# A change to a kernel

A Trainium2 kernel in raw Bass. Each change is traced through the code before it is run; then its result is given, and at the end why.

## The inputs

From the reference program:

~~~python
kernel_name = 'mk_gnn_preln_d2_gnn_r64_ad88f1'
~~~

The reference program's inputs, by name, type and shape:

~~~text
x: float32 [100000, 128]
src: int32 [125000]
dst: int32 [125000]
L0_gnn_W1: float32 [256, 128]
L0_gnn_b1: float32 [128]
L0_gnn_W2: float32 [128, 128]
L0_gnn_b2: float32 [128]
L1_gnn_W_in: float32 [128, 128]
L1_gnn_b_in: float32 [128]
L1_gnn_W_out: float32 [128, 128]
L1_gnn_b_out: float32 [128]
L1_gnn_w_ih: float32 [384, 256]
L1_gnn_w_hh: float32 [384, 128]
L1_gnn_b_ih: float32 [384]
L1_gnn_b_hh: float32 [384]
~~~

## The kernel

This version passes the check below. Parts that the changes do not touch are left out, as marked.

~~~python
from contextlib import ExitStack
import concourse.bass as bass
from concourse import mybir
P = 128
D = 128
# ... lines 6 to 11 stand in the diff
F32 = mybir.dt.float32
F16 = mybir.dt.float16
BF16 = mybir.dt.bfloat16
I32 = mybir.dt.int32
ALU = mybir.AluOpType
ACT = mybir.ActivationFunctionType
AX = mybir.AxisListType.X
RMAX = bass.bass_isa.ReduceOp.max
def sizes(n_nodes, n_edges):
# ... lines 21 to 27 stand in the diff
        self.i, self.c = i, c
        self.peeled = isinstance(i, int)
    @property
    def t(self):
        return self.i * UN + self.c
    def past(self, back):
        return not self.peeled or self.t >= back
    def slot(self, depth, back=0):
        return (self.c - back) % depth
    def count(self, per=1, back=0):
        return (self.i * UN + (self.c - back + 1)) * per
# ... lines 39 to 56 stand in the diff
    TMAX = P * TC
    PAD_KEY = 2 * n_nodes
    NO_LIST = float(1 << 20)
    lists = [nc.dram_tensor(f"lists_{by}", ((CHUNKS + 1) * P, 4), F16, kind="Internal").ap() for by in ("dst", "src")]
    step_dram = nc.dram_tensor("step_dram", (3, TMAX), I32, kind="Internal").ap()
    stepf_dram = nc.dram_tensor("stepf_dram", (3, TMAX), F32, kind="Internal").ap()
    x1_dram = nc.dram_tensor("x1_dram", ((G + 1) * GROUP, D), F32, kind="Internal").ap()
    h1_dram = nc.dram_tensor("h1_dram", ((G + 1) * GROUP, D), F32, kind="Internal").ap()
    ctx = ExitStack()
    with ctx:
        def sb(name, shape, dt):
            return ctx.enter_context(nc.sbuf_tensor(name, shape, dt))
        def ps(name, shape, dt=F32):
            return ctx.enter_context(nc.psum_tensor(name, shape, dt))
        def sem(name):
            return ctx.enter_context(nc.semaphore(name))
        ones_f = sb("ones_f", [P, P], F32)
        ones_b = sb("ones_b", [P, P], BF16)
        ident_f = sb("ident_f", [P, P], F32)
        before = sb("before", [P, P], BF16)
# ... lines 77 to 81 left out
        looped = sb("looped", [P, 1], F32)
        rounds_i = sb("rounds_i", [P, 1], I32)
        n_turns = sb("n_turns", [P, 1], I32)
        with ExitStack() as prep:
            def tb(name, shape, dt):
                return prep.enter_context(nc.sbuf_tensor(name, shape, dt))
# ... lines 88 to 106 left out
            kept_i = tb("kept_i", [P, 8], I32)
            B = tb("B", [P, 4, G], BF16)
# ... lines 109 to 125 left out
            rank_ps = [prep.enter_context(nc.psum_tensor(f"rank_ps{k}", [P, 512], F32)) for k in range(2)]
# ... lines 127 to 175 left out
            def _(pool):
# ... lines 177 to 190 left out
                nc.gpsimd.affine_select(out=ident_f[:, :], in_=ident_f[:, :], compare_op=ALU.not_equal, fill=1.0,
                                        base=0, pattern=[[-1, P]], channel_multiplier=1).then_inc(s_const, 1)
# ... lines 193 to 232 left out
                        pe.wait_ge(sems["onehot"], i * N + n + 1)
# ... lines 234 to 254 left out
            def _(v):
                done = [0]
                def link(ins):
                    done[0] += 1
                    ins.then_inc(s_v, 1)
                    v.wait_ge(s_v, done[0])
# ... lines 261 to 318 left out
                def rank(sems, chain):
                    N = 2 * U * 2
                    PER = 9
                    def onehot(n, i):
# ... lines 323 to 325 left out
                        V.tensor_scalar(B[:, n % 4, :], iota_g[:, :], kb8[:, h, k, u:u + 1], None, ALU.is_equal).then_inc(sems["onehot"], 1)
# ... lines 327 to 361 left out
                def counts():
                    link(V.tensor_copy(nb_f[:, 0, :], rank_ps[0][:, 0:G]))
                    link(V.tensor_copy(nb_f[:, 1, :], rank_ps[1][:, 0:G]))
                    link(V.tensor_scalar(nb_i[:, :, :], nb_f[:, :, :], float(P - 1), None, ALU.add))
                    link(V.tensor_scalar(nb_i[:, :, :], nb_i[:, :, :], 7, None, ALU.arith_shift_right))
                    link(V.tensor_copy(nb_f[:, :, :], nb_i[:, :, :]))
                    link(V.tensor_tensor(chunks[:, :], nb_f[:, 0, :], nb_f[:, 1, :], ALU.max))
                    link(V.tensor_scalar(chunks[:, :], chunks[:, :], 1.0, None, ALU.max))
                    link(V.tensor_reduce(red[:, 4:5], chunks[:, :], AX, ALU.max))
# ... lines 371 to 374 left out
                V.tensor_copy(kept_i[:, 2:3], red[:, 4:5]).then_inc(s_rmax, 1)
# ... lines 376 to 389 left out
                link(V.tensor_scalar(tf[:, 0, :], tt[:, 0, :], float(GROUP), -1.0, ALU.mult, ALU.add))
                link(V.tensor_scalar(tf[:, 1, :], tt[:, 2, :], 0.0, None, ALU.is_gt))
                link(V.tensor_scalar(tf[:, 2, :], tt[:, 2, :], 0.0, -BIG, ALU.is_le, ALU.mult))
                link(V.scalar_tensor_tensor(out=tt[:, 6, :], in0=tt[:, 2, :], scalar=float(G), in1=tt[:, 0, :], op0=ALU.mult, op1=ALU.add))
                link(V.tensor_scalar(tt[:, 7, :], tt[:, 0, :], float(G - 1), None, ALU.is_gt))
                link(V.tensor_scalar(tt[:, 2, :], tt[:, 6, :], -1.0, float(CHUNKS), ALU.mult, ALU.add))
                link(V.tensor_tensor(tt[:, 2, :], tt[:, 2, :], tt[:, 7, :], ALU.mult))
                link(V.tensor_tensor(tt[:, 6, :], tt[:, 6, :], tt[:, 2, :], ALU.add))
                link(V.tensor_copy(ti[:, 0, :], tt[:, 4, :]))
                link(V.tensor_copy(rounds_i[:, :], red[:, 4:5]))
# ... lines 400 to 406 stand in the diff
def layer_max(nc, env):
    G, TMAX, n_nodes, weights, lists = (env[k] for k in ("G", "TMAX", "n_nodes", "weights", "lists"))
# ... lines 409 to 415 stand in the diff
        def ps(name, shape, dt=F32):
            return ctx.enter_context(nc.psum_tensor(name, shape, dt))
        def sem(name):
            return env["ctx"].enter_context(nc.semaphore(name))
        w1a = sb("w1a", [P, D])
        w1b = sb("w1b", [P, D])
        w2 = sb("w2", [P, D])
# ... lines 423 to 428 left out
        looped_i = sb("looped_i", [P, 1], I32)
        step_row = sb("step_row", [1, 2, TMAX], I32)
        step_f = sb("step_f", [P, 3, TMAX])
        ones_h = sb("ones_h", [P, P], F16)
# ... lines 433 to 435 left out
        iota_loc = sb("iota_loc", [P, TILES, P], BF16)
        iota_locf = sb("iota_locf", [P, TILES, P])
        ent = sb("ent", [P, 4, 4], F16)
# ... lines 439 to 445 left out
        idx = sb("idx", [P, 4, 2], I32)
# ... lines 447 to 457 left out
        hT = sb("hT", [P, 2, GROUP])
# ... lines 459 to 462 left out
        part = sb("part", [P, 2, 3, D], BF16)
        rest = sb("rest", [P, 2, D])
        onehot = sb("onehot", [P, 2, GROUP], BF16)
# ... lines 466 to 477 left out
        ps_t = ps("ps_t", [P, 512])
# ... lines 479 to 483 left out
        ps_o = ps("ps_o", [P, 512])
        names = ("weights const prep rep key rank pe dp sorted srt idx bn mv std rs h diff tn te hT hidep hide msge "
                 "scan scT hi r1 mid lo oh self t3 ext t1 t2 cont O x1 bn1 mv1 std1 rs1 h1 raw carry go").split()
        S = {n: sem(f"a_{n}") for n in names}
        d_ent, d_x, d_gat = ([sem(f"a_{n}{q}") for q in range(4)] for n in ("ent_in", "x_in", "gathered"))
# ... lines 489 to 492 left out
        def after(eng, name, st, per=1, back=0):
            if st.past(back):
                eng.wait_ge(S[name], st.count(per, back))
        def landed(eng, sems, st, back=0, per=16):
            if st.past(back):
                eng.wait_ge(sems[st.slot(len(sems), back)], st.landed(len(sems), back, per))
        @block.sync
        def _(sp):
            for tile, src in ((w1a, weights["W1"][0:D, :]), (w1b, weights["W1"][D:2 * D, :]), (w2, weights["W2"]),
                              (b1, weights["b1"].rearrange("(p o) -> p o", o=1)), (b2, weights["b2"].rearrange("(p o) -> p o", o=1))):
                sp.dma_start(tile[:, :], src).then_inc(S["weights"], 16)
            sp.dma_start(step_row[:, :, :], step_dram[0:2, :].rearrange("(o k) t -> o k t", o=1)).then_inc(S["weights"], 16)
            sp.dma_start(step_f[:, :, :], stepf_dram.rearrange("(o k) t -> o k t", o=1).broadcast_to([P, 3, TMAX])).then_inc(S["weights"], 16)
            sp.wait_ge(S["weights"], 7 * 16)
            turns = turns_of(sp)
            def entries_in(st):
                chunk = sp.value_load(step_row[0:1, 1, bass.ds(st.t, 1)], min_val=0, max_val=env["CHUNKS"])
                after(sp, "sorted", st, back=4)
                sp.dma_start(ent[:, st.slot(4), :], lists[0][bass.ds(chunk * P, P), :]).then_inc(d_ent[st.slot(4)], 16)
            def x_in(st):
                base = sp.value_load(step_row[0:1, 0, bass.ds(st.t, 1)], min_val=0, max_val=NPAD - GROUP)
                after(sp, "x1", st, back=UN)
                sp.dma_start(x3[:, st.slot(UN), :, :],
                             x[bass.ds(base, GROUP), :].rearrange("(p t) d -> p t d", t=TILES)).then_inc(d_x[st.slot(4)], 16)
            def rows_out(st):
                base = sp.value_load(step_row[0:1, 0, bass.ds(st.t, 1)], min_val=0, max_val=NPAD - GROUP)
                for name, sems, tile, dram in (("x1", d_x1, x1s, x1_dram), ("h1", d_h1, h1s, h1_dram)):
                    after(sp, name, st, per=1 if name == "x1" else 3)
                    landed(sp, sems, st, back=1)
                    sp.dma_start(dram[bass.ds(base, GROUP), :].rearrange("(p t) d -> p (t d)", t=TILES),
# ... lines 523 to 529 stand in the diff
            G_ = nc.gpsimd
            G_.iota(iota_n[:, :], pattern=[[1, P + 2]], base=-1, channel_multiplier=0, allow_small_or_imprecise_dtypes=True).then_inc(S["const"], 1)
            G_.iota(iota_locf[:, :, :], pattern=[[1, TILES], [TILES, P]], base=1, channel_multiplier=0,
                    allow_small_or_imprecise_dtypes=True).then_inc(S["const"], 1)
            G_.memset(ones_h[:, :], 1.0).then_inc(S["const"], 1)
            G_.memset(eps[:, :], EPS).then_inc(S["const"], 1)
            G_.memset(minus_big[:, :], -BIG).then_inc(S["const"], 1)
            G_.memset(half_before[:, :], -0.5).then_inc(S["const"], 1)
            G_.memset(resT[:, :, :], 0.0).then_inc(S["const"], 1)
            pool.wait_ge(S["const"], 7)
            G_.affine_select(out=half_before[:, :], in_=half_before[:, :], compare_op=ALU.is_gt, fill=0.0, base=0,
                             pattern=[[-1, P]], channel_multiplier=1).then_inc(S["const"], 1)
            G_.affine_select(out=ident_h[:, :], in_=ones_h[:, :], compare_op=ALU.is_equal, fill=0.0, base=0,
                             pattern=[[-1, P]], channel_multiplier=1).then_inc(S["const"], 1)
            turns = turns_of(pool)
            def gather(st):
                after(pool, "idx", st, per=3)
                after(pool, "h", st, per=5, back=4)
                pool.sem_inc(S["go"], 1)
# ... lines 549 to 556 left out
            def low_part(st):
# ... lines 558 to 562 left out
        def _(act):
            A = nc.scalar
            turns = turns_of(act)
# ... lines 566 to 572 left out
            def normalize(st):
# ... lines 574 to 576 left out
                for q in range(5):
                    rows = x3[:, st.slot(UN), q, :] if q < 3 else xg[:, st.slot(4), q - 3, :]
                    A.activation(h[:, st.slot(2), q, :], rows, ACT.Relu, bias=nm[:, st.slot(4), q:q + 1],
                                 scale=rs[:, st.slot(4), q:q + 1]).then_inc(S["h"], 1)
            def columns(st):
# ... lines 582 to 595 left out
            def high_part(st):
# ... lines 597 to 619 left out
        def _(pe):
            T = nc.tensor
            turns = turns_of(pe)
# ... lines 623 to 638 left out
            def turn_rows(st):
                after(pe, "h", st, per=5)
                after(pe, "hT", st, per=2, back=1)
                for q in range(3):
                    mm = T.transpose(ps_t[:, q * P:(q + 1) * P], h[:, st.slot(2), q, :], ident_f[:, :])
# ... lines 644 to 685 left out
        def _(v):
            V = nc.vector
            done = [0]
            def link(ins):
                done[0] += 1
                ins.then_inc(S["prep"], 1)
                v.wait_ge(S["prep"], done[0])
# ... lines 693 to 697 left out
            turns = turns_of(v)
            rounds = v.value_load(rounds_i[0:1, 0:1], min_val=1, max_val=env["ROUNDS"])
            has_loops = v.value_load(looped_i[0:1, 0:1], min_val=0, max_val=1)
# ... lines 701 to 716 left out
            def row_numbers(st):
# ... lines 718 to 734 left out
            def statistics(st):
# ... lines 736 to 739 left out
                for q in range(5):
                    rows = x3[:, st.slot(UN), q, :] if q < 3 else xg[:, st.slot(4), q - 3, :]
# ... lines 742 to 744 left out
                v.sem_inc(S["go"], 1)
# ... lines 746 to 777 left out
                v.sem_inc(S["go"], 1)
# ... lines 779 to 784 left out
            def add_x(st):
# ... lines 786 to 789 left out
                v.sem_inc(S["go"], 1)
                with v.If(has_loops > 0):
                    V.tensor_tensor(x1s[:, st.slot(4), :], x_rows, ps_o[:, 0:GROUP], ALU.add).then_inc(S["x1"], 1)
                with v.Else():
                    after(v, "x1", st, back=1)
                    V.tensor_scalar(raw[:, 0, :], ps_o[:, 0:GROUP], -BIG / 2, None, ALU.is_gt).then_inc(S["raw"], 1)
                    v.wait_ge(S["raw"], st.count(2) - 1)
                    V.tensor_tensor(raw[:, 1, :], ps_o[:, 0:GROUP], raw[:, 0, :], ALU.mult).then_inc(S["raw"], 1)
                    v.wait_ge(S["raw"], st.count(2))
# ... lines 799 to 801 left out
                for q in range(3):
                    V.bn_stats(stats1[:, st.slot(2), q, :], x1s[:, st.slot(4), q * D:(q + 1) * D]).then_inc(S["bn1"], 1)
                after(v, "bn1", st, per=3)
                after(v, "std1", st, back=2)
                v.sem_inc(S["go"], 1)
                for q in range(3):
                    V.bn_aggr(mv1[:, st.slot(2), q, :], stats1[:, st.slot(2), q, :]).then_inc(S["mv1"], 1)
            def scales1(st):
                after(v, "std1", st)
                after(v, "h1", st, per=3, back=2)
                V.reciprocal(rs1[:, st.slot(2), :], std1[:, st.slot(2), :]).then_inc(S["rs1"], 1)
                v.wait_ge(S["rs1"], st.count(2) - 1)
                V.scalar_tensor_tensor(out=nm1[:, st.slot(2), :], in0=mv1[:, st.slot(2), :, 0], scalar=-1.0, in1=rs1[:, st.slot(2), :],
                                       op0=ALU.mult, op1=ALU.mult).then_inc(S["rs1"], 1)
            loop(v, turns, [(11, add_x), (12, scales1), (6, scales), (3, row_numbers), (2, rank_edges), (1, repeat_places), (5, statistics),
                            (8, remainder), (8, one_hot), (7, run_maximum), (9, add_absence)])
def layer_gru(nc, env):
    G, TMAX, weights, lists, out = (env[k] for k in ("G", "TMAX", "weights", "lists", "out"))
    x1_dram, h1_dram, step_dram, stepf_dram = (env[k] for k in ("x1_dram", "h1_dram", "step_dram", "stepf_dram"))
# ... lines 821 to 827 stand in the diff
        def ps(name):
            return ctx.enter_context(nc.psum_tensor("gp_" + name, [P, 512], F32))
        w_in = sb("w_in", [P, D])
        w_out = sb("w_out", [P, D])
        w_ih = sb("w_ih", [P, 3, 2 * D])
        w_hh = sb("w_hh", [P, 3, D])
        w_ihT = sb("w_ihT", [P, 2, H3])
        lhs = sb("lhs", [P, 3, H3])
        b_side = sb("b_side", [P, 2])
        b_ih = sb("b_ih", [P, 3])
        b_hh = sb("b_hh", [P, 3])
# ... lines 839 to 868 stand in the diff
        pre = sb("pre", [P, 2, GROUP])
        n = sb("n", [P, 4, GROUP])
        d = sb("d", [P, 2, GROUP])
# ... lines 872 to 880 stand in the diff
        block = ctx.enter_context(nc.Block())
        N_LOADS = 6 + 6 + 2
        def turns_of(eng):
            return eng.value_load(n_turns[0:1, 0:1], min_val=1, max_val=max_turns)
        def after(eng, name, st, per=1, back=0):
            if st.past(back):
                eng.wait_ge(S[name], st.count(per, back))
        def landed(eng, sems, st, back=0, per=16):
            if st.past(back):
                eng.wait_ge(sems[st.slot(len(sems), back)], st.landed(len(sems), back, per))
        @block.sync
        def _(sp):
            def load(tile, src):
                sp.dma_start(tile, src).then_inc(S["weights"], 16)
# ... lines 895 to 900 left out
            for tile, name in ((b_ih, "b_ih"), (b_hh, "b_hh")):
                for g in range(3):
                    load(tile[:, g:g + 1], weights[name][g * D:(g + 1) * D].rearrange("(p o) -> p o", o=1))
            load(step_row[:, :, :], step_dram[0:2, :].rearrange("(o k) t -> o k t", o=1))
            load(step_f[:, :, :], stepf_dram.rearrange("(o k) t -> o k t", o=1).broadcast_to([P, 3, TMAX]))
            sp.wait_ge(S["weights"], N_LOADS * 16)
            turns = turns_of(sp)
            def base_of(st):
                return sp.value_load(step_row[0:1, 0, bass.ds(st.t, 1)], min_val=0, max_val=NPAD - GROUP)
            def group_rows(dram, base):
# ... lines 911 to 924 stand in the diff
                sp.dma_start(x_rows[:, st.slot(4), :], group_rows(x1_dram, base)).then_inc(d_x[st.slot(4)], 16)
            def rows_out(st):
                base = base_of(st)
# ... lines 928 to 935 stand in the diff
            G_ = nc.gpsimd
# ... lines 937 to 946 stand in the diff
                after(pool, "low", st, back=4)
                pool.sem_inc(S["go"], 1)
                for k in range(2):
                    G_.indirect_dma_start(out=rows[:, st.slot(4), k, :], out_offset=None, in_=h1_dram[:, :],
                                          in_offset=bass.IndirectOffsetOnAxis(ap=idx[:, st.slot(4), k:k + 1], axis=0)
# ... lines 952 to 1005 stand in the diff
                after(act, "rh", st, back=2)
                A.activation(r[:, st.slot(2), :], ps_r[:, 0:GROUP], ACT.Sigmoid, bias=b_gate[:, 0:1]).then_inc(S["r"], 1)
            def update_gate(st):
                after(act, "zg", st)
                after(act, "e", st, back=4)
                A.activation(z[:, st.slot(4), :], ps_z[:, 0:GROUP], ACT.Sigmoid, bias=b_gate[:, 1:2]).then_inc(S["z"], 1)
            def candidate(st):
                after(act, "pre", st)
                after(act, "f", st, back=4)
                after(act, "d", st, back=4)
# ... lines 1016 to 1024 stand in the diff
            pe.wait_ge(S["weights"], N_LOADS * 16)
            for g in range(3):
                for side in range(2):
                    T.transpose((ps_r, ps_z)[side][:, g * D:(g + 1) * D], w_ih[:, g, side * D:(side + 1) * D], ident_f[:, :])
# ... lines 1029 to 1082 stand in the diff
                    gate(ps_r, 0, (0, 1, 2), "rg", False)
                    gate(ps_nh, 2, (2,), "nhg", False)
# ... lines 1085 to 1091 stand in the diff
                    gate(ps_ni, 2, (0, 1), "nig", True)
            def turn_out(st):
                after(pe, "f", st)
                after(pe, "out", st, back=1)
# ... lines 1096 to 1102 stand in the diff
            done = [0]
            def link(ins):
                done[0] += 1
                ins.then_inc(S["prep"], 1)
# ... lines 1107 to 1122 stand in the diff
            link(V.tensor_tensor(b_gate[:, 0:2], c_sum[:, 0:2], b_hh[:, 0:2], ALU.add))
            link(V.tensor_copy(b_gate[:, 2:3], c_sum[:, 2:3]))
# ... lines 1125 to 1188 stand in the diff
                V.tensor_tensor(f[:, st.slot(2), :], n[:, st.slot(4), :], e[:, st.slot(2), :], ALU.add).then_inc(S["f"], 1)
            def add_x(st):
                landed(v, d_x, st)
# ... lines 1192 to 1199 stand in the diff
    groups, cols, _, _ = sizes(n, e)
    x_pad = np.zeros(((groups + 1) * GROUP, D), x.dtype)
    x_pad[:n] = x
    src_pad = np.zeros(P * cols, src.dtype)
    src_pad[:e] = src
# ... lines 1205 to 1207 left out
def kernel(**inputs):
# ... lines 1209 to 1222 left out
    rows = (sizes(n_nodes, n_edges)[0] + 1) * GROUP
# ... lines 1224 to 1227 left out
~~~

## The check

Each version is built for the chip and then run in the instruction-level simulator with its race detector on. The run must end, and the outputs must be finite and agree with the reference within bounds. A version can fail by a data race, a semaphore race, a deadlock, NaN or inf, wrong values, a read of memory that it has not written, or a refusal by the build. The simulator fills memory that was never written with NaN and refuses most reads of bytes that still belong to an earlier tile.

## Change 1, to the kernel above

~~~diff
--- before.py
+++ after.py
@@ -6,6 +6,7 @@
 TILES = 3
 GROUP = TILES * P
 UN = 8
+PEEL = 3
 U = 8
 BIG = 3.0e38
 EPS = 1e-5
@@ -21,7 +22,7 @@
     groups = -(-n_nodes // GROUP)
     cols = -(-n_edges // (P * 2 * U)) * 2 * U
     rounds = -(-n_edges // P)
-    steps = max(2, -(-(groups + 2 * rounds + 2 * UN) // P))
+    steps = max(2, -(-(groups + 2 * rounds + (PEEL + 1) * UN) // P))
     return groups, cols, rounds, steps
 class Step:
     def __init__(self, i, c):
@@ -39,18 +40,18 @@
     def landed(self, turns, back=0, per=16):
         return (self.i * (UN // turns) + ((self.c - back) // turns + 1)) * per
 def loop(eng, turns, stages):
-    for n in range(2 * UN):
+    for n in range(PEEL * UN):
         for lag, stage in stages:
             if n >= lag:
                 stage(Step(0, n - lag))
     with eng.Fori(0, turns) as i:
-        for n in range(2 * UN, 3 * UN):
+        for n in range(PEEL * UN, (PEEL + 1) * UN):
             for lag, stage in stages:
                 stage(Step(i, n - lag))
     for n in range(max(lag for lag, _ in stages)):
         for lag, stage in stages:
             if n < lag:
-                stage(Step(turns, 2 * UN + n - lag))
+                stage(Step(turns, PEEL * UN + n - lag))
 def build(nc, n_nodes, n_edges, x, src, dst, weights, out):
     G, COLS, ROUNDS, TC = sizes(n_nodes, n_edges)
     CHUNKS = ROUNDS * G
@@ -400,7 +401,7 @@
                 link(V.tensor_copy(ti[:, 1, :], tt[:, 6, :]))
                 link(V.tensor_scalar(kept_i[:, 4:5], ends[:, G - 1:G], float(UN), None, ALU.add))
                 link(V.tensor_scalar(kept_i[:, 5:6], kept_i[:, 4:5], 3, None, ALU.arith_shift_right))
-                link(V.tensor_scalar(n_turns[:, 0:1], kept_i[:, 5:6], -2.0, None, ALU.add))
+                link(V.tensor_scalar(n_turns[:, 0:1], kept_i[:, 5:6], -float(PEEL), None, ALU.add))
                 V.memset(ti[:, 2, :], 0).then_inc(s_tab, 1)
         layer_max(nc, locals())
         layer_gru(nc, locals())
@@ -409,7 +410,7 @@
     x, x1_dram, h1_dram, step_dram, stepf_dram = (env[k] for k in ("x", "x1_dram", "h1_dram", "step_dram", "stepf_dram"))
     ones_f, ones_b, ident_f, n_turns, looped, rounds_i = (env[k] for k in ("ones_f", "ones_b", "ident_f", "n_turns", "looped", "rounds_i"))
     NPAD = (G + 1) * GROUP
-    max_turns = TMAX // UN - 2
+    max_turns = TMAX // UN - PEEL
     with ExitStack() as ctx:
         def sb(name, shape, dt=F32):
             return ctx.enter_context(nc.sbuf_tensor(name, shape, dt))
@@ -523,7 +524,7 @@
                                  tile[:, st.slot(4), :]).then_inc(sems[st.slot(2)], 16)
             loop(sp, turns, [(0, entries_in), (4, x_in), (12, rows_out)])
             for sems in (d_x1, d_h1):
-                landed(sp, sems, Step(turns, 2 * UN - 1))
+                landed(sp, sems, Step(turns, PEEL * UN - 1))
                 sp.sem_inc(S["carry"], 1)
         @block.gpsimd
         def _(pool):
@@ -821,7 +822,7 @@
     ones_b, ident_f, n_turns, looped, rounds_i = (env[k] for k in ("ones_b", "ident_f", "n_turns", "looped", "rounds_i"))
     NPAD = (G + 1) * GROUP
     H3 = 3 * D
-    max_turns = TMAX // UN - 2
+    max_turns = TMAX // UN - PEEL
     with ExitStack() as ctx:
         def sb(name, shape, dt=F32):
             return ctx.enter_context(nc.sbuf_tensor("g_" + name, shape, dt))
@@ -839,30 +840,30 @@
         b_gate = sb("b_gate", [P, 4])
         c_gate = sb("c_gate", [P, 2, 3])
         c_sum = sb("c_sum", [P, 3])
-        c_rows = sb("c_rows", [1, 2, H3])
+        c_pick = sb("c_pick", [P, 2, TILES, 2 * TILES])
+        c_rows = sb("c_rows", [2 * TILES, TILES, H3])
         step_row = sb("step_row", [1, 2, TMAX], I32)
         step_f = sb("step_f", [P, 3, TMAX])
         own_part = sb("own_part", [P, TMAX])
         looped_i = sb("looped_i", [P, 1], I32)
         iota_loc = sb("iota_loc", [P, TILES, P])
-        ent = sb("ent", [P, 4, 2, 4], F16)
+        ent = sb("ent", [P, UN, 2, 4], F16)
         idx = sb("idx", [P, 4, 2], I32)
         rows = sb("rows", [P, 4, 2, D])
-        part = sb("part", [P, 2, 2, 2, D], F16)
+        part = sb("part", [P, 4, 2, 2, D], F16)
         onehot = sb("onehot", [P, 2, 2, GROUP], F16)
-        ones_h = sb("ones_h", [P, P], F16)
-        goes_on = sb("goes_on", [P, UN, 1])
-        h_rows = sb("h_rows", [P, 4, TILES, D])
+        ones_h = sb("ones_h", [P, 1], F16)
+        h_rows = sb("h_rows", [P, 4, TILES * D])
         x_rows = sb("x_rows", [P, 4, TILES * D])
-        hT = sb("hT", [P, 4, GROUP])
+        hT = sb("hT", [P, UN, GROUP])
         sums = sb("sums", [P, 2, 2, GROUP])
         fresh = sb("fresh", [P, 2, GROUP])
-        edges = sb("edges", [P, 2, 2, GROUP])
-        total = sb("total", [P, 2, GROUP])
-        count = sb("count", [P, 2, 2, GROUP])
-        none = sb("none", [P, 2, 2, GROUP])
-        share = sb("share", [P, 2, GROUP])
-        mean = sb("mean", [P, 2, 2, GROUP])
+        edges = sb("edges", [P, 2, 2, TILES])
+        count = sb("count", [P, 2, 2, TILES])
+        share = sb("share", [P, 2, 2, TILES])
+        mean = sb("mean", [P, 2, 2 * GROUP + P])
+        mT0 = sb("mT0", [P, 2, GROUP])
+        mT1 = sb("mT1", [P, 2, GROUP + P])
         r = sb("r", [P, 2, GROUP])
         z = sb("z", [P, 4, GROUP])
         rh = sb("rh", [P, 2, GROUP])
@@ -872,9 +873,10 @@
         e = sb("e", [P, 2, GROUP])
         f = sb("f", [P, 2, GROUP])
         out_rows = sb("out_rows", [P, 4, GROUP])
-        ps_s, ps_c, ps_r, ps_z, ps_nh, ps_ni, ps_t, ps_o = (ps(q) for q in ("s", "c", "r", "z", "nh", "ni", "t", "o"))
-        names = ("weights const prep turned wcopy idx high low oh agg0 agg1 sum cnt plus mean tn hT rg zg nhg nig r z rh pre n d e f "
-                 "to out goes total none fresh go share").split()
+        ps_s0, ps_s1, ps_r, ps_z, ps_nh, ps_ni, ps_t, ps_o = (ps(q) for q in ("s0", "s1", "r", "z", "nh", "ni", "t", "o"))
+        ps_s = (ps_s0, ps_s1)
+        names = ("weights const prep turned wcopy idx high low oh agg edges sum fresh count share mean tn tm0 tm1 hT mT0 mT1 "
+                 "rg zg nhg nig r z rh pre n d e f to out go").split()
         S = {q: env["ctx"].enter_context(nc.semaphore(f"g_{q}")) for q in names}
         d_ent, d_gat, d_h, d_x, d_out = ([env["ctx"].enter_context(nc.semaphore(f"g_{q}{k}")) for k in range(depth)]
                                          for q, depth in (("ent_in", 4), ("gathered", 4), ("h_in", 4), ("x_in", 4), ("rows_out", 2)))
@@ -911,14 +913,16 @@
                 return dram[bass.ds(base, GROUP), :].rearrange("(p t) d -> p (t d)", t=TILES)
             def entries_in(st):
                 chunk = sp.value_load(step_row[0:1, 1, bass.ds(st.t, 1)], min_val=0, max_val=env["CHUNKS"])
-                after(sp, "oh", st, per=2, back=4)
+                after(sp, "oh", st, per=2, back=UN)
                 after(sp, "idx", st, back=4)
                 for k in range(2):
-                    sp.dma_start(ent[:, st.slot(4), k, :], lists[k][bass.ds(chunk * P, P), :]).then_inc(d_ent[st.slot(4)], 16)
+                    sp.dma_start(ent[:, st.slot(UN), k, :], lists[k][bass.ds(chunk * P, P), :]).then_inc(d_ent[st.slot(4)], 16)
             def h_in(st):
                 base = base_of(st)
                 after(sp, "tn", st, back=4)
-                sp.dma_start(h_rows[:, st.slot(4), :, :].rearrange("p t d -> p (t d)"), group_rows(h1_dram, base)).then_inc(d_h[st.slot(4)], 16)
+                sp.sem_inc(S["go"], 1)
+                after(sp, "sum", st, per=2, back=4)
+                sp.dma_start(h_rows[:, st.slot(4), :], group_rows(h1_dram, base)).then_inc(d_h[st.slot(4)], 16)
             def x_in(st):
                 base = base_of(st)
                 after(sp, "out", st, back=4)
@@ -928,8 +932,8 @@
                 after(sp, "out", st)
                 landed(sp, d_out, st, back=1)
                 sp.dma_start(group_rows(out, base), out_rows[:, st.slot(4), :]).then_inc(d_out[st.slot(2)], 16)
-            loop(sp, turns, [(0, entries_in), (2, h_in), (7, x_in), (9, rows_out)])
-            landed(sp, d_out, Step(turns, 2 * UN - 1))
+            loop(sp, turns, [(0, entries_in), (5, h_in), (11, x_in), (15, rows_out)])
+            landed(sp, d_out, Step(turns, PEEL * UN - 1))
             sp.sem_inc(S["go"], 1)
         @block.gpsimd
         def _(pool):
@@ -937,10 +941,8 @@
             G_.iota(iota_loc[:, :, :], pattern=[[1, TILES], [TILES, P]], base=1, channel_multiplier=0,
                     allow_small_or_imprecise_dtypes=True).then_inc(S["const"], 1)
             G_.memset(ones_h[:, :], 1.0).then_inc(S["const"], 1)
-            pool.wait_ge(S["prep"], 8)
+            pool.wait_ge(S["prep"], 12 + 2 * TILES)
             turns = turns_of(pool)
-            rounds = pool.value_load(rounds_i[0:1, 0:1], min_val=1, max_val=env["ROUNDS"])
-            has_loops = pool.value_load(looped_i[0:1, 0:1], min_val=0, max_val=1)
             def gather(st):
                 after(pool, "idx", st)
                 after(pool, "high", st, back=4)
@@ -952,54 +954,34 @@
                                           ).then_inc(d_gat[st.slot(4)], 16)
             def low_part(st):
                 after(pool, "high", st)
-                after(pool, "agg1", st, back=2)
-                G_.tensor_tensor(part[:, st.slot(2), 1, :, :], rows[:, st.slot(4), :, :], part[:, st.slot(2), 0, :, :],
+                after(pool, "agg", st, back=4)
+                G_.tensor_tensor(part[:, st.slot(4), 1, :, :], rows[:, st.slot(4), :, :], part[:, st.slot(4), 0, :, :],
                                  ALU.subtract).then_inc(S["low"], 1)
-            def counts(k):
-                def stage(st):
-                    s2 = st.slot(2)
-                    after(pool, "cnt", st, per=2, back=0) if k else pool.wait_ge(S["cnt"], st.count(2) - 1)
-                    after(pool, "mean", st, per=2, back=2)
-                    after(pool, "goes", st)
-                    pool.sem_inc(S["go"], 1)
-                    with pool.If(rounds > 1):
-                        if st.past(1):
-                            G_.tensor_scalar(total[:, k, :], edges[:, 1 - s2, k, :], goes_on[:, st.slot(UN), :], None, ALU.mult).then_inc(S["total"], 1)
-                            pool.wait_ge(S["total"], st.count(4, 1) - 3 + 2 * k)
-                            G_.tensor_tensor(edges[:, s2, k, :], edges[:, s2, k, :], total[:, k, :], ALU.add).then_inc(S["total"], 1)
-                            pool.wait_ge(S["total"], st.count(4, 1) - 2 + 2 * k)
-                            pool.sem_inc(S["go"], 1)
-                    G_.tensor_scalar(count[:, s2, k, :], edges[:, s2, k, :], looped[:, :], 1.0, ALU.add, ALU.max).then_inc(S["plus"], 1)
-                    with pool.If(has_loops < 1):
-                        if st.past(2):
-                            after(pool, "nig", st, back=2)
-                            pool.sem_inc(S["go"], 1)
-                        G_.tensor_scalar(none[:, s2, k, :], edges[:, s2, k, :], 0.5, None, ALU.is_lt).then_inc(S["none"], 1)
-                return stage
             def blend(st):
                 s2 = st.slot(2)
                 after(pool, "n", st)
                 after(pool, "e", st, back=2)
-                G_.tensor_tensor(d[:, s2, :], hT[:, st.slot(4), :], n[:, st.slot(4), :], ALU.subtract).then_inc(S["d"], 1)
+                G_.tensor_tensor(d[:, s2, :], hT[:, st.slot(UN), :], n[:, st.slot(4), :], ALU.subtract).then_inc(S["d"], 1)
                 after(pool, "d", st)
                 after(pool, "z", st)
                 after(pool, "f", st, back=2)
                 G_.tensor_tensor(e[:, s2, :], z[:, st.slot(4), :], d[:, s2, :], ALU.mult).then_inc(S["e"], 1)
-            loop(pool, turns, [(1, gather), (6, blend), (3, low_part), (4, counts(0)), (4, counts(1))])
+            loop(pool, turns, [(12, blend), (6, low_part), (3, gather)])
         @block.scalar
         def _(act):
             A = nc.scalar
-            act.wait_ge(S["prep"], 8)
+            act.wait_ge(S["prep"], 12 + 2 * TILES)
             turns = turns_of(act)
             def high_part(st):
                 landed(act, d_gat, st, per=32)
-                after(act, "agg1", st, back=2)
-                A.copy(part[:, st.slot(2), 0, :, :], rows[:, st.slot(4), :, :]).then_inc(S["high"], 1)
-            def counts(k):
+                after(act, "agg", st, back=4)
+                A.copy(part[:, st.slot(4), 0, :, :], rows[:, st.slot(4), :, :]).then_inc(S["high"], 1)
+            def mean_columns(k):
                 def stage(st):
-                    after(act, f"agg{k}", st)
-                    after(act, "plus", st, per=2, back=1)
-                    A.copy(edges[:, st.slot(2), k, :], ps_c[:, 0:GROUP]).then_inc(S["cnt"], 1)
+                    after(act, f"tm{k}", st)
+                    after(act, "nig", st, back=2)
+                    tile = (mT0, mT1)[k]
+                    A.copy(tile[:, st.slot(2), :], ps_t[:, 0:tile.shape[2]]).then_inc(S[f"mT{k}"], 1)
                 return stage
             def reset_gate(st):
                 after(act, "rg", st)
@@ -1016,9 +998,9 @@
                 A.activation(n[:, st.slot(4), :], pre[:, st.slot(2), :], ACT.Tanh, bias=b_gate[:, 2:3]).then_inc(S["n"], 1)
             def columns(st):
                 after(act, "tn", st)
-                after(act, "d", st, back=4)
-                A.copy(hT[:, st.slot(4), :], ps_t[:, 0:GROUP]).then_inc(S["hT"], 1)
-            loop(act, turns, [(6, candidate), (3, high_part), (4, counts(0)), (5, reset_gate), (5, update_gate), (4, counts(1)), (3, columns)])
+                after(act, "d", st, back=UN)
+                A.copy(hT[:, st.slot(UN), :], ps_t[:, 0:GROUP]).then_inc(S["hT"], 1)
+            loop(act, turns, [(7, columns), (8, mean_columns(0)), (11, candidate), (8, mean_columns(1)), (9, reset_gate), (9, update_gate), (5, high_part)])
         @block.tensor
         def _(pe):
             T = nc.tensor
@@ -1029,54 +1011,66 @@
                 mm = T.transpose(ps_nh[:, g * D:(g + 1) * D], w_hh[:, g, :], ident_f[:, :])
             mm.then_inc(S["turned"], 1)
             pe.wait_ge(S["wcopy"], 3)
-            T.matmul(ps_s[:, 0:H3], w_in[:, :], w_ihT[:, 0, :], start=True, stop=True)
-            T.matmul(ps_c[:, 0:H3], w_out[:, :], w_ihT[:, 1, :], start=True, stop=True)
-            T.matmul(ps_ni[0:1, 0:H3], b_side[:, 0:1], w_ihT[:, 0, :], start=True, stop=True)
-            T.matmul(ps_t[0:1, 0:H3], b_side[:, 1:2], w_ihT[:, 1, :], start=True, stop=True)
+            T.matmul(ps_s0[:, 0:H3], w_in[:, :], w_ihT[:, 0, :], start=True, stop=True)
+            T.matmul(ps_s1[:, 0:H3], w_out[:, :], w_ihT[:, 1, :], start=True, stop=True)
+            pe.wait_ge(S["prep"], 2 + 2 * TILES)
+            for t, bank in enumerate((ps_ni, ps_t, ps_r)):
+                for side in range(2):
+                    T.matmul(bank[0:2 * TILES, 0:H3], c_pick[:, side, t, :], w_ihT[:, side, :], start=(side == 0), stop=(side == 1))
             for side in range(2):
                 for g in range(3):
                     mm = T.matmul(ps_o[:, side * 3 + g:side * 3 + g + 1], w_ihT[:, side, g * D:(g + 1) * D], b_side[:, side:side + 1],
                                   start=True, stop=True)
             mm.then_inc(S["turned"], 1)
-            pe.wait_ge(S["prep"], 8)
+            pe.wait_ge(S["prep"], 12 + 2 * TILES)
             turns = turns_of(pe)
             has_loops = pe.value_load(looped_i[0:1, 0:1], min_val=0, max_val=1)
             def turn_h(st):
                 landed(pe, d_h, st)
-                after(pe, "hT", st, back=1)
-                for q in range(3):
-                    mm = T.transpose(ps_t[:, q * P:(q + 1) * P], h_rows[:, st.slot(4), q, :], ident_f[:, :])
+                after(pe, "mT1", st, back=2)
+                for q in range(TILES):
+                    mm = T.transpose(ps_t[:, q * P:(q + 1) * P], h_rows[:, st.slot(4), q * D:(q + 1) * D], ident_f[:, :])
                 mm.then_inc(S["tn"], 1)
-            def aggregate(k):
+            def turn_mean(k):
                 def stage(st):
-                    s2 = st.slot(2)
                     if k == 0:
-                        after(pe, "low", st)
-                        after(pe, "oh", st, per=2)
-                        after(pe, "sum", st, per=2, back=1)
-                        after(pe, "cnt", st, per=2, back=1)
+                        after(pe, "mean", st)
+                        pe.wait_ge(S["hT"], st.count() + 1)
                     else:
-                        pe.wait_ge(S["sum"], st.count(2) - 1)
-                        pe.wait_ge(S["cnt"], st.count(2) - 1)
-                    for q in range(2):
-                        T.matmul(ps_s[:, 0:GROUP], part[:, s2, q, k, :], onehot[:, s2, k, :], start=(q == 0), stop=(q == 1))
-                    T.matmul(ps_c[:, 0:GROUP], ones_h[:, :], onehot[:, s2, k, :], start=True, stop=True).then_inc(S[f"agg{k}"], 1)
+                        after(pe, "mT0", st)
+                    for q in range(TILES + k):
+                        mm = T.transpose(ps_t[:, q * P:(q + 1) * P], mean[:, st.slot(2), (k * TILES + q) * D:(k * TILES + q + 1) * D], ident_f[:, :])
+                    mm.then_inc(S[f"tm{k}"], 1)
                 return stage
+            def aggregate(st):
+                after(pe, "low", st)
+                after(pe, "oh", st, per=2)
+                after(pe, "sum", st, per=2, back=1)
+                after(pe, "edges", st, per=2, back=1)
+                for k in range(2):
+                    for t in range(TILES):
+                        chosen = onehot[:, st.slot(2), k, t * P:(t + 1) * P]
+                        for q in range(2):
+                            T.matmul(ps_s[k][:, t * D:(t + 1) * D], chosen, part[:, st.slot(4), q, k, :], start=(q == 0), stop=(q == 1),
+                                     skip_group_check=True)
+                        mm = T.matmul(ps_s[k][:, GROUP + t:GROUP + t + 1], chosen, ones_h[:, :], start=True, stop=True, skip_group_check=True)
+                mm.then_inc(S["agg"], 1)
             def gates(st):
                 s2 = st.slot(2)
-                after(pe, "mean", st, per=2)
+                after(pe, "mT1", st)
                 after(pe, "hT", st)
                 after(pe, "r", st, back=1)
                 after(pe, "z", st, back=1)
                 after(pe, "pre", st, back=1)
-                moving = (mean[:, s2, 0, :], mean[:, s2, 1, :], hT[:, st.slot(4), :])
+                moving = (mT0[:, s2, :], mT1[:, s2, 0:GROUP], hT[:, st.slot(UN), :])
                 def gate(bank, g, sides, name, corrected):
                     for q, side in enumerate(sides):
                         last = q == len(sides) - 1 and not corrected
                         mm = T.matmul(bank[:, 0:GROUP], lhs[:, side, g * D:(g + 1) * D], moving[side], start=(q == 0), stop=last)
                     if corrected:
-                        for k in range(2):
-                            mm = T.matmul(bank[:, 0:GROUP], c_rows[0:1, k, g * D:(g + 1) * D], none[0:1, s2, k, :], start=False, stop=(k == 1))
+                        for t in range(TILES):
+                            mm = T.matmul(bank[:, t * P:(t + 1) * P], c_rows[:, t, g * D:(g + 1) * D], mT1[0:2 * TILES, s2, GROUP:GROUP + P],
+                                          start=False, stop=True, skip_group_check=True)
                     mm.then_inc(S[name], 1)
                 pe.sem_inc(S["go"], 1)
                 with pe.If(has_loops > 0):
@@ -1085,7 +1079,6 @@
                     gate(ps_z, 1, (0, 1, 2), "zg", False)
                     gate(ps_ni, 2, (0, 1), "nig", False)
                 with pe.Else():
-                    after(pe, "none", st, per=2)
                     gate(ps_r, 0, (0, 1, 2), "rg", True)
                     gate(ps_nh, 2, (2,), "nhg", False)
                     gate(ps_z, 1, (0, 1, 2), "zg", True)
@@ -1096,7 +1089,7 @@
                 for q in range(3):
                     mm = T.transpose(ps_o[:, q * P:(q + 1) * P], f[:, st.slot(2), q * P:(q + 1) * P], ident_f[:, :])
                 mm.then_inc(S["to"], 1)
-            loop(pe, turns, [(4, aggregate(0)), (5, gates), (8, turn_out), (4, aggregate(1)), (3, turn_h)])
+            loop(pe, turns, [(7, turn_h), (7, aggregate), (8, turn_mean(0)), (14, turn_out), (8, turn_mean(1)), (9, gates)])
         @block.vector
         def _(v):
             V = nc.vector
@@ -1107,16 +1100,23 @@
                 v.wait_ge(S["prep"], done[0])
             v.wait_ge(S["weights"], N_LOADS * 16)
             v.wait_ge(S["const"], 2)
+            link(V.memset(c_pick[:, :, :, :], 0.0))
+            link(V.memset(mean[:, :, 2 * GROUP:2 * GROUP + P], 0.0))
+            for k in range(2):
+                for t in range(TILES):
+                    link(V.tensor_scalar(c_pick[:, k, t, k * TILES + t:k * TILES + t + 1], b_side[:, k:k + 1], -1.0, None, ALU.mult))
+            link(V.memset(edges[:, :, :, :], 0.0))
+            link(V.memset(sums[:, :, :, :], 0.0))
             v.wait_ge(S["turned"], 1)
             V.tensor_copy(w_ihT[:, 0, :], ps_r[:, 0:H3]).then_inc(S["wcopy"], 1)
             V.tensor_copy(w_ihT[:, 1, :], ps_z[:, 0:H3]).then_inc(S["wcopy"], 1)
             V.tensor_copy(lhs[:, 2, :], ps_nh[:, 0:H3]).then_inc(S["wcopy"], 1)
             v.wait_ge(S["turned"], 2)
-            V.tensor_copy(lhs[:, 0, :], ps_s[:, 0:H3]).then_inc(S["wcopy"], 1)
-            V.tensor_copy(lhs[:, 1, :], ps_c[:, 0:H3]).then_inc(S["wcopy"], 1)
-            V.tensor_scalar(c_rows[:, 0, :], ps_ni[0:1, 0:H3], -1.0, None, ALU.mult).then_inc(S["wcopy"], 1)
-            V.tensor_scalar(c_rows[:, 1, :], ps_t[0:1, 0:H3], -1.0, None, ALU.mult).then_inc(S["wcopy"], 1)
-            v.wait_ge(S["wcopy"], 7)
+            V.tensor_copy(lhs[:, 0, :], ps_s0[:, 0:H3]).then_inc(S["wcopy"], 1)
+            V.tensor_copy(lhs[:, 1, :], ps_s1[:, 0:H3]).then_inc(S["wcopy"], 1)
+            for t, bank in enumerate((ps_ni, ps_t, ps_r)):
+                V.tensor_copy(c_rows[:, t, :], bank[0:2 * TILES, 0:H3]).then_inc(S["wcopy"], 1)
+            v.wait_ge(S["wcopy"], 5 + TILES)
             link(V.tensor_copy(c_gate[:, :, :], ps_o[:, 0:6].rearrange("p (s g) -> p s g", s=2)))
             link(V.tensor_tensor(c_sum[:, :], c_gate[:, 0, :], c_gate[:, 1, :], ALU.add))
             link(V.tensor_tensor(c_sum[:, :], c_sum[:, :], b_ih[:, :], ALU.add))
@@ -1125,64 +1125,73 @@
             link(V.tensor_copy(b_gate[:, 3:4], b_hh[:, 2:3]))
             link(V.tensor_scalar(own_part[:, :], step_f[:, 1, :], 0.0, looped[:, :], ALU.is_equal, ALU.mult))
             link(V.tensor_copy(looped_i[:, :], looped[:, :]))
+            link(V.memset(fresh[:, :, :], 0.0))
+            link(V.memset(share[:, :, :, :], 0.0))
             turns = turns_of(v)
             rounds = v.value_load(rounds_i[0:1, 0:1], min_val=1, max_val=env["ROUNDS"])
             def row_numbers(st):
                 landed(v, d_ent, st, per=32)
                 landed(v, d_gat, st, back=4, per=32)
-                V.scalar_tensor_tensor(out=idx[:, st.slot(4), :], in0=ent[:, st.slot(4), :, 0], scalar=256.0, in1=ent[:, st.slot(4), :, 1],
+                V.scalar_tensor_tensor(out=idx[:, st.slot(4), :], in0=ent[:, st.slot(UN), :, 0], scalar=256.0, in1=ent[:, st.slot(UN), :, 1],
                                        op0=ALU.mult, op1=ALU.add).then_inc(S["idx"], 1)
             def one_hots(st):
-                after(v, "agg1", st, back=2)
+                after(v, "agg", st, back=2)
                 for k in range(2):
-                    V.tensor_scalar(onehot[:, st.slot(2), k, :], iota_loc[:, :, :].rearrange("p t r -> p (t r)"), ent[:, st.slot(4), k, 2:3],
+                    V.tensor_scalar(onehot[:, st.slot(2), k, :], iota_loc[:, :, :].rearrange("p t r -> p (t r)"), ent[:, st.slot(UN), k, 2:3],
                                     None, ALU.is_equal).then_inc(S["oh"], 1)
-                after(v, "plus", st, per=2, back=UN)
-                V.tensor_copy(goes_on[:, st.slot(UN), :], step_f[:, 1, bass.ds(st.t, 1)]).then_inc(S["goes"], 1)
-            def add_sums(k):
-                def stage(st):
-                    s2 = st.slot(2)
-                    after(v, f"agg{k}", st)
-                    after(v, "hT", st)
-                    after(v, "mean", st, per=2, back=2)
-                    v.sem_inc(S["go"], 1)
-                    with v.If(rounds > 1):
-                        if st.past(1):
-                            after(v, "sum", st, per=2, back=1)
-                            V.scalar_tensor_tensor(out=fresh[:, k, :], in0=hT[:, st.slot(4), :], scalar=own_part[:, bass.ds(st.t, 1)],
-                                                   in1=ps_s[:, 0:GROUP], op0=ALU.mult, op1=ALU.add).then_inc(S["fresh"], 1)
-                            v.wait_ge(S["fresh"], st.count(2, 1) - 1 + k)
-                            V.scalar_tensor_tensor(out=sums[:, s2, k, :], in0=sums[:, 1 - s2, k, :], scalar=step_f[:, 1, bass.ds(st.t, 1)],
-                                                   in1=fresh[:, k, :], op0=ALU.mult, op1=ALU.add).then_inc(S["sum"], 1)
-                        else:
-                            V.scalar_tensor_tensor(out=sums[:, s2, k, :], in0=hT[:, st.slot(4), :], scalar=looped[:, :],
-                                                   in1=ps_s[:, 0:GROUP], op0=ALU.mult, op1=ALU.add).then_inc(S["sum"], 1)
-                    with v.Else():
-                        V.scalar_tensor_tensor(out=sums[:, s2, k, :], in0=hT[:, st.slot(4), :], scalar=looped[:, :],
-                                               in1=ps_s[:, 0:GROUP], op0=ALU.mult, op1=ALU.add).then_inc(S["sum"], 1)
-                return stage
-            def means(k):
-                def stage(st):
-                    s2 = st.slot(2)
-                    v.wait_ge(S["plus"], st.count(2) - (1 - k))
-                    after(v, "mean", st, per=2, back=1)
-                    V.reciprocal(share[:, k, :], count[:, s2, k, :]).then_inc(S["share"], 1)
-                    v.wait_ge(S["share"], st.count(2) - (1 - k))
-                    v.wait_ge(S["sum"], st.count(2) - (1 - k))
-                    after(v, "nig", st, back=2)
-                    V.tensor_tensor(mean[:, s2, k, :], sums[:, s2, k, :], share[:, k, :], ALU.mult).then_inc(S["mean"], 1)
-                return stage
-            def before_tanh(st):
+            def add_sums(st):
                 s2 = st.slot(2)
+                after(v, "agg", st)
+                after(v, "edges", st, per=2, back=1)
+                for k in range(2):
+                    V.scalar_tensor_tensor(out=edges[:, s2, k, :], in0=edges[:, 1 - s2, k, :], scalar=step_f[:, 1, bass.ds(st.t, 1)],
+                                           in1=ps_s[k][:, GROUP:GROUP + TILES], op0=ALU.mult, op1=ALU.add).then_inc(S["edges"], 1)
+                landed(v, d_h, st)
+                after(v, "mean", st, back=2)
+                v.sem_inc(S["go"], 1)
+                def whole(out, scalar, k, name):
+                    V.scalar_tensor_tensor(out=out, in0=h_rows[:, st.slot(4), :], scalar=scalar, in1=ps_s[k][:, 0:GROUP],
+                                           op0=ALU.mult, op1=ALU.add).then_inc(S[name], 1)
+                with v.If(rounds > 1):
+                    after(v, "sum", st, per=2, back=1)
+                    for k in range(2):
+                        whole(fresh[:, k, :], own_part[:, bass.ds(st.t, 1)], k, "fresh")
+                    after(v, "fresh", st, per=2)
+                    for k in range(2):
+                        V.scalar_tensor_tensor(out=sums[:, s2, k, :], in0=sums[:, 1 - s2, k, :], scalar=step_f[:, 1, bass.ds(st.t, 1)],
+                                               in1=fresh[:, k, :], op0=ALU.mult, op1=ALU.add).then_inc(S["sum"], 1)
+                with v.Else():
+                    for k in range(2):
+                        whole(sums[:, s2, k, :], looped[:, :], k, "sum")
+            def counts(st):
+                s2 = st.slot(2)
+                after(v, "edges", st, per=2)
+                after(v, "tm1", st, back=2)
+                V.tensor_scalar(count[:, s2, :, :], edges[:, s2, :, :], looped[:, :], 1.0, ALU.add, ALU.max).then_inc(S["count"], 1)
+                V.tensor_scalar(mean[:, s2, 2 * GROUP:2 * GROUP + 2 * TILES], edges[:, s2, :, :].rearrange("p k t -> p (k t)"), 0.5, None,
+                                ALU.is_lt).then_inc(S["count"], 1)
+            def shares(st):
+                after(v, "count", st, per=2)
+                V.reciprocal(share[:, st.slot(2), :, :], count[:, st.slot(2), :, :]).then_inc(S["share"], 1)
+            def means(st):
+                s2 = st.slot(2)
+                after(v, "share", st)
+                after(v, "sum", st, per=2)
+                V.tensor_tensor(mean[:, s2, 0:2 * GROUP].rearrange("p (k d) -> p k d", d=D),
+                                sums[:, s2, :, :].rearrange("p k (t d) -> p (k t) d", d=D),
+                                share[:, s2, :, :].rearrange("p k t -> p (k t)").unsqueeze(2).to_broadcast([P, 2 * TILES, D]),
+                                ALU.mult).then_inc(S["mean"], 1)
+            def reset_part(st):
                 after(v, "r", st)
                 after(v, "nhg", st)
                 after(v, "pre", st, back=2)
-                V.scalar_tensor_tensor(out=rh[:, s2, :], in0=ps_nh[:, 0:GROUP], scalar=b_gate[:, 3:4], in1=r[:, s2, :],
+                V.scalar_tensor_tensor(out=rh[:, st.slot(2), :], in0=ps_nh[:, 0:GROUP], scalar=b_gate[:, 3:4], in1=r[:, st.slot(2), :],
                                        op0=ALU.add, op1=ALU.mult).then_inc(S["rh"], 1)
+            def before_tanh(st):
                 after(v, "rh", st)
                 after(v, "nig", st)
                 after(v, "n", st, back=2)
-                V.tensor_tensor(pre[:, s2, :], ps_ni[:, 0:GROUP], rh[:, s2, :], ALU.add).then_inc(S["pre"], 1)
+                V.tensor_tensor(pre[:, st.slot(2), :], ps_ni[:, 0:GROUP], rh[:, st.slot(2), :], ALU.add).then_inc(S["pre"], 1)
             def new_h(st):
                 after(v, "e", st)
                 after(v, "to", st, back=2)
@@ -1192,8 +1201,8 @@
                 after(v, "to", st)
                 landed(v, d_out, st, back=4)
                 V.tensor_tensor(out_rows[:, st.slot(4), :], x_rows[:, st.slot(4), :], ps_o[:, 0:GROUP], ALU.add).then_inc(S["out"], 1)
-            loop(v, turns, [(5, means(1)), (7, new_h), (1, row_numbers), (3, one_hots), (4, add_sums(0)), (8, add_x), (5, before_tanh),
-                            (4, means(0)), (4, add_sums(1))])
+            loop(v, turns, [(10, before_tanh), (7, add_sums), (7, counts), (13, new_h), (7, shares), (2, row_numbers), (6, one_hots), (14, add_x),
+                            (7, means), (9, reset_part)])
 def layout(x, src, dst):
     import numpy as np
     n, e = x.shape[0], src.shape[0]
~~~

### Trace

1. Hunks in order.
- `PEEL = 3`; `sizes` reserves `(PEEL + 1) * UN` spare steps.
- `loop`: prologue 24, body n = 24..31, tail offset 24.
- `n_turns`, both `max_turns` and the final `landed` calls use PEEL.
- Buffers in `layer_gru`: new `c_pick`, `mT0`, `mT1`; `c_rows` becomes [6,3,384]; `ent` and `hT` get 8 slots, `part` 4; `edges`, `count`, `share` shrink to per-row scalars; `total`, `none`, `goes_on` go. `ps_c` becomes `ps_s1`. Semaphore names change.
- SP: `ent` slots; `h_in` waits on `sum` too; lags 0/5/11/15.
- Pool: both `counts` stages go, lags 12/6/3, prep wait is 18.
- ACT: `mean_columns(0/1)` copy `ps_t` to `mT0`/`mT1`; lags change.
- PE: `c_pick` matmuls, `turn_mean(0/1)`, a swapped `aggregate`, correction through `c_rows`/`mT1`.
- DVE: preparatory memsets, `add_sums`, `counts`, `shares`, `means`, `reset_part`, new lags.

2. Step coverage. Let T = 8*turns + 24. For lag L the prologue runs 24-L steps, the body 8*turns, the tail L, so every stage runs exactly T steps, 0..T-1. L = 15 fits in 24. T equals 8*((ends+8)>>3), at most ends+8, inside TMAX. `turns` must be at least 1, so ends must be at least 24; with 100000 nodes there are 261 groups of at least one chunk each, so it is.

3. Preparation counts. DVE links: `c_pick` 1, `mean` 2, six column writes 8, `edges` 9, `sums` 10. PE's `wait_ge(S["prep"], 2 + 2 * TILES)` = 8 covers `c_pick`. Then `c_gate` 11, `c_sum` 12 and 13, `b_gate` 14, 15, 16, `own_part` 17, `looped_i` 18. The wait `12 + 2 * TILES` = 18 therefore covers `looped_i`. Memsets 19 and 20 serve DVE alone, and `link` waits for them. `wcopy` is 3+2+3 = 8 = `5 + TILES`. `ps_r` is reused by a `c_pick` matmul only after `wcopy` 3, when DVE has copied it out.

4. Is the correction arithmetic right? Bank t, row k*3+t holds -b_side_k times w_ihT_k; its other rows are zero. `mean[:, 768:774]` holds flags in order (k t), and the fourth transpose in `turn_mean(1)` reads columns 768..895 into `ps_t` columns 384..511, then `mT1[0:6, 384:512]`. K = 6 on both operands, starting at partition 0. Columns 774..895 come from the memset. The values agree.

5. Swapped aggregation. Column t*128+p of the one-hot stands for row 1+t+3p, which matches `h_rows` in `(p t) d` order. `chosen` is [128,128], `part` [128,128], both F16; output columns t*128.. plus 384+t, at most 387 of 512. Does a `start` wipe an open sum? The Trainium skill's PSUM page says a first matmul clears bits of the whole bank on its quadrants, but not data. Each pair q=0,1 finishes before the next `start`, so no sum is interrupted. In `gate` the correction uses `start=False` on columns whose bits the full-width matmul set, so it accumulates.

6. DVE buffers. `edges[s2]` is overwritten at s, last read by `counts(s-2)`; `shares(s-2)` waited on `count`. `sums[s2]` and `mean[s2]`: `after(v, "mean", st, back=2)` and `tm1` back 2. `fresh`: `sum` back 1. `share[s2]`: the mean wait back 2. `ps_s` is rewritten by PE only after `sum` and `edges` of s-1. All are ordered. The broadcast `share` operand is a zero-step free dimension in SBUF, with partitions still from dim 0.

7. Other slots. `part` (4) is held by `agg` back 4 in both writers. `hT` (8) is freed by `d` back 8, which follows the gates through `n`. `ent` (8) is freed by `oh` back 8, and `d_ent` reuse is held by `idx` back 4. `h_rows` (4) waits on `tn` and on `sum` back 4, so both readers are done.

8. Steady-state order, trip n. PE: `turn_h(n-7)` needs `mT1(n-9)` from ACT's trip n-1; `aggregate(n-7)` needs `low(n-7)` from Pool's trip n-1 and `sum(n-8)`; `turn_mean(0)(n-8)` needs `mean(n-8)` from DVE's trip n-1 and `hT(n-7)`, which ACT produces first in trip n. `turn_mean(1)` needs `mT0(n-8)`, ACT's second stage. `gates(n-9)` needs `pre(n-10)`, DVE's first stage of trip n. No cycle in the middle.

9. `ps_t` rotation. The bank is used in the order h(s+1), mean0(s), mean1(s), so `turn_mean(0)` waits for the copy of h(s+1):
`pe.wait_ge(S["hT"], st.count() + 1)`.
With `count() = s + 1` this asks for s+2 increments. First trip, s = 0 at n = 8: it asks 2; `columns(0)` and `columns(1)` have run by ACT's trip 8. Body, i = 0, n = 24, s = 16: it asks 18; `columns(17)` is the 18th. Both are met.

10. Last trip. Tail n = 7, lag 8: `Step(turns, 24 + 7 - 8)` has c = 23, so `count()` = 8*turns + 24 = T, and the wait asks T+1. Who increments `S["hT"]`? Only `A.copy(hT[:, st.slot(UN), :], ...).then_inc(S["hT"], 1)` in `columns`, once per step. Lag 7 gives 17 in the prologue, 8*turns in the body and 7 in the tail: T in total. At tail n = 7, `if n < lag` is false for lag 7 on ACT and PE, so no step T exists. Could `layer_max` help? Its semaphores are named `a_…`, these `g_…`, and are distinct. The value stops at T and the wait for T+1 never passes.

11. Consequence. PE stops before the transposes of `turn_mean(0)` at T-1. `tm0`, `mT0`, `tm1`, `mT1` and then `gates(T-1)` never arrive. ACT stops in `mean_columns(0)` on `tm0`, DVE and Pool stop on what follows from them, and SP never gets the last `out`. This depends on neither the data nor the timing, given turns of at least 1.

12. Weighing. The shared banks, slots and count of preparation links close, and no race was found before the tail. The unmatched wait of step 10 is certain on every schedule. The forecast is a hang in the last PE step of `layer_gru`.

Verdict before the run: it deadlocks (chance of passing: 3 in 100).

### Result

The version failed with a data race.

~~~text
PsumBankConflict: PSUM bank conflict (core 0): PE WRITE(gp_t) and the earlier Activation READ(gp_t) both use PSUM bank 6, partitions 0-31, and nothing orders them: the earlier instruction is Activation instruction #4491 and engine PE is only synchronized with Activation instructions through #4489.
Prior Instruction I-14546 : ACT TensorCopy wait:S[g_tn]>=1 out=[dt.float32@g_hT_set:[[3072, 128], [1, 384]]] in=[dt.float32@gp_t_set:[[512, 128], [1, 384]]]  update:S[g_hT]++1
Current Instruction I-15384 :  PE Matmult wait:S[g_h_in1]>=16 out=[dt.float32@gp_t_set:[[512, 128], [1, 128]]] in=[dt.float32@ident_f_set:[[128, 128], [1, 128]], dt.float32@g_h_rows_set+384:[[1536, 128], [1, 128]]] start_tensor_calc=True stop_tensor_calc=True is_transpose=True tile_size=(128, 128) tile_position=(0, 0) 
~~~

## Trying a fix

The message pairs the Activation copy with `S[g_tn]>=1`, `columns(0)`, with PE's first transpose behind `S[g_h_in1]>=16`, `turn_h(1)`; PE knows Activation through #4489, the copy is #4491. The new `after(pe, "mT1", st, back=2)` is skipped at step 1, since `past(2)` fails, and replaced `after(pe, "hT", st, back=1)`. PE needs a wait for each `hT` before the next write of `ps_t`. The tail has the same slip twice: `st.count() + 1` asks for T+1 increments of T, as step 10 says, and `turn_mean(0)` at T-1 has no `turn_h(T)` to wait for `mT1(T-2)`. A lag-7 waiting stage after `aggregate` cures the first two without an extra count and keeps `aggregate` ahead of the wait; `mT1` back 1 cures the third.

~~~diff
--- before.py
+++ after.py
@@ -1032,9 +1032,11 @@
                     mm = T.transpose(ps_t[:, q * P:(q + 1) * P], h_rows[:, st.slot(4), q * D:(q + 1) * D], ident_f[:, :])
                 mm.then_inc(S["tn"], 1)
+            def h_copied(st):
+                after(pe, "hT", st)
             def turn_mean(k):
                 def stage(st):
                     if k == 0:
                         after(pe, "mean", st)
-                        pe.wait_ge(S["hT"], st.count() + 1)
+                        after(pe, "mT1", st, back=1)
                     else:
                         after(pe, "mT0", st)
@@ -1090,5 +1092,5 @@
                     mm = T.transpose(ps_o[:, q * P:(q + 1) * P], f[:, st.slot(2), q * P:(q + 1) * P], ident_f[:, :])
                 mm.then_inc(S["to"], 1)
-            loop(pe, turns, [(7, turn_h), (7, aggregate), (8, turn_mean(0)), (14, turn_out), (8, turn_mean(1)), (9, gates)])
+            loop(pe, turns, [(7, turn_h), (7, aggregate), (7, h_copied), (8, turn_mean(0)), (14, turn_out), (8, turn_mean(1)), (9, gates)])
         @block.vector
         def _(v):
~~~

At n = 7 PE waits for `hT` 1 before `turn_h(1)`; afterwards `h_copied` asks for n-6, the old steady value, and its last wait asks T. `columns(n-7)` is ACT's first stage, so no cycle is visible. `mT1(s-1)` comes from the trip before. The remaining risk is a fault elsewhere that the early stop hid, such as in the left-out lines. Chance of passing: 85 in 100.

The patched version passed the check.

The run confirms that the patched version passes in the simulator, not that each hunk was needed; it was not run on a chip. By the code it cures the race: `h_copied` waits for `hT` 1 before `turn_h(1)` and asks for at most T. It keeps the lags of change 1; what its wait at n = 7 rules out is the overlap of `turn_h(1)` with `columns(0)`, which was the fault. No run tested the `mT1` wait with `back=1` alone.

## Why change 1 failed

Every write of `ps_t` has to be ordered after the last copy out of it, in the peeled steps too. From step 2 on, `mT1(s-2)` implied `hT(s-1)`; at step 1 nothing gave that order. Before the change the `hT` wait in `turn_h` gave it, and so did `aggregate(1)` at step 0, whose wait for `sum` 1 stood behind the `hT` wait in `add_sums`; the diff removed both.

The code leaves the order open. The Trainium skill's PSUM page gives `PSUM_COLLISION` with wrong data for an overlap (not run); a late copy could also lose `h(0)`.

The trace in hindsight. Step 8 stopped short with a sentence that is true of the steady state: "`turn_h(n-7)` needs `mT1(n-9)` from ACT's trip n-1". It used the wait only to look for a cycle in the middle, and did not ask what it emits at step 1. Step 9 named the rotation of `ps_t` and ran the first trip for `turn_mean(0)`, but passed over `turn_h(1)`, which comes earlier on PE.

Step 12's claim that the shared banks "close" is therefore false, and its "no race was found before the tail" reports only that the search missed this one. The count in step 10 holds on recount: 17 + 8*turns + 7 = T increments against a wait for T+1. That hang would come after step 1, so the checker met the race first; the hang itself was not run. The patched version lacks it, since `h_copied` is a lag-7 stage and its last wait asks for T.

Step 6 also has a false detail that does no harm: `counts(s-2)` is not the last reader of `edges[s2]`, because `add_sums(s-1)` reads that slot as `edges[:, 1 - s2, k, :]`. The `edges` wait with `back=1` in `add_sums(s)` orders that read before the overwrite.

The trace also left out that `turn_mean(0)` at T-1 has no `turn_h(T)` before it to wait for `mT1(T-2)`. The wait for T+1 would have stopped PE before that write, so mending the count alone would have exposed it.

To carry over. When a wait that guards a reused bank or slot is removed or replaced, list the uses of that memory for the peeled steps where `past(back)` is false, and for the last steps of the tail, and find what orders each write after the previous read there.
